# A change to a kernel

A Trainium2 kernel in raw Bass. Each change is traced through the code before it is run; then its result is given, and at the end why.

## The inputs

From the reference program:

~~~python
kernel_name = 'mk_decoder_preln_d4_seqx_r8_326c61'
~~~

The reference program's inputs, by name, type and shape:

~~~text
x: float32 [64, 64, 128]
ctx_1024: float32 [64, 64, 128]
mask_BxS2_ff1: float32 [64, 64]
L0_attn_w_qkv: float32 [128, 384]
L0_attn_w_proj: float32 [128, 128]
L0_attn_b_proj: float32 [128]
L0_xattn_Wq: float32 [128, 128]
L0_xattn_bq: float32 [128]
L0_xattn_Wk: float32 [128, 128]
L0_xattn_bk: float32 [128]
L0_xattn_Wv: float32 [128, 128]
L0_xattn_bv: float32 [128]
L0_xattn_Wo: float32 [128, 128]
L0_xattn_bo: float32 [128]
L0_ffn_W1: float32 [128, 32]
L0_ffn_b1: float32 [32]
L0_ffn_W2: float32 [32, 8]
L0_ffn_b2: float32 [8]
L0_ffn_Wa: float32 [8, 128, 512]
L0_ffn_Wb: float32 [8, 512, 128]
L1_attn_WQ: float32 [1024, 128]
L1_attn_bQ: float32 [1024]
L1_attn_WK: float32 [1024, 128]
L1_attn_bK: float32 [1024]
L1_attn_WV: float32 [1024, 128]
L1_attn_bV: float32 [1024]
L1_attn_WO: float32 [128, 1024]
L1_attn_bO: float32 [128]
L1_attn_Wg: float32 [1024, 128]
L1_attn_bg: float32 [1024]
L1_attn_alpha_logit: float32 [16, 64]
L1_attn_ln_gamma: float32 [128]
L1_attn_ln_beta: float32 [128]
L1_xattn_W_o: float32 [128, 128]
L1_ffn_gate_w: float32 [128, 8]
L1_ffn_sh_gate: float32 [128, 256]
L1_ffn_sh_up: float32 [128, 256]
L1_ffn_sh_down: float32 [256, 128]
L1_ffn_rt_gate: float32 [8, 128, 256]
L1_ffn_rt_up: float32 [8, 128, 256]
L1_ffn_rt_down: float32 [8, 256, 128]
L2_attn_w_in: float32 [128, 512]
L2_attn_b_in: float32 [512]
L2_attn_w_conv: float32 [4, 256]
L2_attn_b_conv: float32 [256]
L2_attn_w_x: float32 [256, 96]
L2_attn_w_dt: float32 [64, 256]
L2_attn_A_log: float32 [256, 16]
L2_attn_D: float32 [256]
L2_attn_w_out: float32 [256, 128]
L2_xattn_Wq_c: float32 [128, 128]
L2_xattn_bq_c: float32 [128]
L2_xattn_Wk_s: float32 [128, 128]
L2_xattn_bk_s: float32 [128]
L2_xattn_Wv_s: float32 [128, 128]
L2_xattn_bv_s: float32 [128]
L2_xattn_Wq_s: float32 [128, 128]
L2_xattn_bq_s: float32 [128]
L2_xattn_Wk_c: float32 [128, 128]
L2_xattn_bk_c: float32 [128]
L2_xattn_Wv_c: float32 [128, 128]
L2_xattn_bv_c: float32 [128]
L2_xattn_Wg: float32 [128, 256]
L2_xattn_bg: float32 [128]
L2_ffn_weight: float32 [128, 128]
L2_ffn_ln_gamma: float32 [128]
L2_ffn_ln_beta: float32 [128]
L3_attn_time_maa_k: float32 [1, 1, 128]
L3_attn_time_maa_v: float32 [1, 1, 128]
L3_attn_time_maa_r: float32 [1, 1, 128]
L3_attn_time_maa_g: float32 [1, 1, 128]
L3_attn_time_decay: float32 [16, 1]
L3_attn_time_faaaa: float32 [16, 1]
L3_attn_Wr: float32 [128, 128]
L3_attn_Wk: float32 [128, 128]
L3_attn_Wv: float32 [128, 128]
L3_attn_Wg: float32 [128, 128]
L3_attn_Wo: float32 [128, 128]
L3_attn_ln_w: float32 [128]
L3_attn_ln_b: float32 [128]
L3_xattn_wq: float32 [128, 1024]
L3_xattn_wk: float32 [128, 1024]
L3_xattn_wv: float32 [128, 1024]
L3_xattn_wo: float32 [1024, 128]
L3_xattn_bo: float32 [128]
L3_xattn_w1: float32 [128, 512]
L3_xattn_b1: float32 [512]
L3_xattn_w2: float32 [512, 128]
L3_xattn_b2: float32 [128]
L3_xattn_ln1_g: float32 [128]
L3_xattn_ln1_b: float32 [128]
L3_xattn_ln2_g: float32 [128]
L3_xattn_ln2_b: float32 [128]
L3_ffn_gate_w: float32 [128, 8]
L3_ffn_gate_b: float32 [8]
L3_ffn_w1: float32 [8, 128, 512]
L3_ffn_b1: float32 [8, 512]
L3_ffn_w2: float32 [8, 512, 128]
L3_ffn_b2: float32 [8, 128]
L3_ffn_ln_g: float32 [128]
L3_ffn_ln_b: float32 [128]
~~~

## The kernel

This version passes the check below. Parts that the changes do not touch are left out, as marked.

~~~python
from contextlib import ExitStack, contextmanager
import concourse.bass as bass
from concourse import mybir
F32 = mybir.dt.float32
I32 = mybir.dt.int32
ALU = mybir.AluOpType
ACT = mybir.ActivationFunctionType
AX = mybir.AxisListType
P = 128
S = 64
D = 128
NT = 4
# ... lines 13 to 23 left out
def semaphores(nc, title, names):
    CNT[0]+=1
    return {n: nc.alloc_semaphore(f"{title}_{CNT[0]}_{n}") for n in names.split()}
# ... lines 27 to 33 left out
class Chain:
    def __init__(self, eng, sem):
        self.eng, self.sem, self.n = eng, sem, 0
    def step(self, ins):
        self.n += 1
        ins.then_inc(self.sem, 1)
        self.eng.wait_ge(self.sem, self.n)
# ... lines 41 to 50 left out
LN_SEMS = "ln_stats ln_mean ln_std ln_rstd ln_xn ln_tr ln_xT "
# ... lines 52 to 111 left out
    for step in steps["before"] + ["v0", "v1"]:
        order[step, 0] = len(order)
    for g in range(NG):
        for step in steps["slots"]:
# ... lines 116 to 118 left out
    for step in ("ot", "y"):
# ... lines 120 to 124 left out
def softmax_attention(nc, title, e, kind, W, mask=None):
    scale = float(HD) ** -0.5
    n = NG * NT
    use = misc_order(kind)
# ... lines 129 to 131 left out
    with block_of(nc, title, names) as (block, s):
# ... lines 133 to 169 left out
        def _(pe):
# ... lines 171 to 198 left out
            def output(g):
                if 0 <= g:
                    project_out(pe, e, bank7("y", g), [(oT, out_w)], None).then_inc(s["misc_mm"], 1)
# ... lines 202 to 285 left out
            for i in range(n):
# ... lines 287 to 295 left out
                if j == 3:
                    output(g - 1)
# ... lines 298 to 318 left out
            output(NG - 1)
# ... lines 320 to 430 left out
        def _(v):
# ... lines 432 to 474 left out
            def residual(g):
                if 0 <= g:
                    v.wait_ge(s["misc_mm"], use["y", g] + 1)
                    if kind is not PLAIN:
                        v.wait_ge(s["xb_done"], g + 1)
                    v.tensor_tensor(e.X(g), e.bank(7), e.X(g), ALU.add).then_inc(s["misc_cp"], 1)
# ... lines 481 to 488 left out
            for i in range(n):
# ... lines 490 to 509 left out
                if j == 3:
                    residual(g - 1)
            back(n - 2)
            back(n - 1)
            residual(NG - 1)
def top_mask(v, own, e, tmp, vals, keep, n, k, parts=P):
    cmp_, eq = tmp[0:parts, 0:n * 64], tmp[0:parts, 512:512 + n * 64]
    shape = [parts, n, 8, 8]
# ... lines 518 to 522 left out
    own.step(v.tensor_tensor(tiles(eq, n), tiles(eq, n), repeat(e.lower[0:parts, :], n), ALU.mult))
# ... lines 524 to 526 left out
E = 8
FC = 4
NG = 8
class PipedNorm:
    def __init__(self, e, s, room, src, dst, eps, dstT=None, bank=None, pre="ln", step=D):
        self.e, self.src, self.dst, self.eps, self.dstT, self.bank = e, src, dst, eps, dstT, bank
        self.step = step
# ... lines 534 to 557 left out
    def offset(self, q, g, nb, raw, sem):
# ... lines 559 to 564 left out
        q.tensor_scalar(nb, nb, -1.0, None, ALU.mult).then_inc(sem, 1)
        q.wait_ge(sem, g + 1)
# ... lines 567 to 621 left out
TN_SEMS = "ln_stats ln_mean ln_var ln_rstd ln_xn ln_tr ln_xT ln_xn2 ln_own "
def norm_sems(pre):
    return " ".join(f"{pre}_{n}" for n in "stats mean var rstd xn tr xT".split()) + " "
PN_SEMS = "ln_stats ln_mean ln_var ln_rstd ln_xn ln_tr ln_xT "
# ... lines 626 to 628 left out
        self.arena, self.at = arena, 0
# ... lines 630 to 679 left out
def zone_ffn(nc, e, W):
# ... lines 681 to 685 left out
    with block_of(nc, "zone_ffn", names) as (block, s):
# ... lines 687 to 697 left out
        lg, keep, count, pad, ends, offs, pos, here = (small[:, i * E:(i + 1) * E] for i in range(8))
# ... lines 699 to 704 left out
        before, total = e.bank(5)[0:NS, 0:E], e.bank(5)[:, E:2 * E]
# ... lines 706 to 975 left out
class Places:
# ... lines 977 to 979 left out
        self.oh, self.tot, self.cum, self.one = (room.take(n) for _ in range(4))
# ... lines 981 to 984 left out
    def count(self, pe, before, total):
# ... lines 986 to 1016 left out
def top1_ffn(nc, e, W):
# ... lines 1018 to 1024 left out
    with block_of(nc, "top1_ffn", names) as (block, s):
# ... lines 1026 to 1030 left out
        at = Places(e, s, room, W, NG * NT, T)
# ... lines 1032 to 1040 left out
        lg_ps, before, total = e.bank(6)[:, 0:NG * NT * E], e.bank(5)[:, 0:256], e.bank(5)[:, 256:512]
# ... lines 1042 to 1070 left out
        def _(pe):
# ... lines 1072 to 1131 left out
            at.count(pe, before, total)
# ... lines 1133 to 1194 left out
        def _(v):
# ... lines 1196 to 1214 left out
            def gated(g):
                for c in range(IC):
                    v.wait_ge(s["silu_done"], IC * g + c + 1)
                    v.wait_ge(s["gu_mm"], 2 * IC * g + 2 * c + 2)
                    if g >= 2:
                        v.wait_ge(s["down_mm"], g - 1)
                    v.tensor_tensor(act(g)[:, c * GT:(c + 1) * GT], e.bank(2 + c), sil(g)[:, c * GT:(c + 1) * GT],
                                    ALU.mult).then_inc(s["act_done"], 1)
# ... lines 1223 to 1251 left out
            for g in range(NG):
                scaled(g)
                gated(g)
# ... lines 1255 to 1272 left out
def top2_ffn(nc, e, W, out):
# ... lines 1274 to 1279 left out
    with block_of(nc, "top2_ffn", names) as (block, s):
# ... lines 1281 to 1289 left out
        at = Places(e, s, room, W, C, T)
# ... lines 1291 to 1299 left out
        lg_ps, before, total = e.bank(6)[:, 0:n * E], e.bank(4), e.bank(5)
# ... lines 1301 to 1338 left out
        def _(pe):
# ... lines 1340 to 1380 left out
            at.count(pe, before, total)
# ... lines 1382 to 1457 left out
        def _(v):
# ... lines 1459 to 1464 left out
            def first_of(values, top, sem=None):
# ... lines 1466 to 1538 left out
def decay_attention(nc, e, W):
# ... lines 1540 to 1542 left out
    with block_of(nc, "decay_attention", names) as (block, s):
# ... lines 1544 to 1548 left out
        at = room.pair(GT)
        og = lambda k: og_all[:, (k % ring) * GT:(k % ring + 1) * GT]
        @block.tensor
        def _(pe):
# ... lines 1553 to 1597 left out
            def output(g, k):
                pe.wait_ge(s["og_done"], WC * (g + 1))
                pe.wait_ge(s["q_done"], min(k + 2, n))
                project_out(pe, e, e.bank(0), [(og(WC * g + c), W("WO")[:, c * D:(c + 1) * D]) for c in range(WC)],
                            None).then_inc(s["y_mm"], 1)
            ln.turn(pe, 0)
            project(0)
            for k in range(n):
# ... lines 1606 to 1610 left out
                if c == 0 and g >= 1:
                    output(g - 1, k)
# ... lines 1613 to 1615 left out
            output(NG - 1, n - 1)
# ... lines 1617 to 1640 left out
        def _(v):
# ... lines 1642 to 1671 left out
            def gated(k):
                v.wait_ge(s["o_mm"], k + 1)
                v.wait_ge(s["g_done"], k + 1)
                if k >= ring:
                    v.wait_ge(s["y_mm"], (k - ring) // WC + 1)
                v.tensor_tensor(og(k).rearrange("p (n b t) -> p b n t", b=2, t=S), halves(e.bank(6, 2)),
                                gate(k).rearrange("p (n b t) -> p b n t", b=2, t=S), ALU.mult).then_inc(s["og_done"], 1)
            def residual(g):
                v.wait_ge(s["y_mm"], g + 1)
                v.wait_ge(s["x_res"], g + 1)
                v.tensor_tensor(e.X(g), e.bank(0), e.X(g), ALU.add).then_inc(s["x_done"], 1)
# ... lines 1683 to 1688 left out
            for k in range(n):
# ... lines 1690 to 1693 left out
                gated(k)
                if c == 0 and g >= 1:
                    residual(g - 1)
                if c == 1 and g + 1 < NG:
                    ln.stats(v, g + 1)
            residual(NG - 1)
def attention_mlp_order():
    one, two = {}, {}
    for step in ("ctx", "xn"):
        one[step, 0] = len(one)
# ... lines 1704 to 1723 left out
def norm_attention_mlp(nc, e, W):
# ... lines 1725 to 1729 left out
    with block_of(nc, "norm_attention_mlp", names) as (block, s):
# ... lines 1731 to 1748 left out
        def _(pe):
# ... lines 1750 to 1758 left out
            def turn(out, src, sem, g):
                for j in range(NT):
                    pe.wait_ge(sem, NT * g + j + 1)
# ... lines 1762 to 1807 left out
            def output(k):
                g, c = k // WC, k % WC
                pe.wait_ge(s["og_done"], k + 1)
                if c == 0 and g >= 1:
                    pe.wait_ge(s["x2_done"], g)
                for j in range(NT):
                    o = e.bank(7)[:, j * P:(j + 1) * P]
                    ins = pe.matmul(o, og(k)[:, j * P:(j + 1) * P], W("wo")[:, c * D:(c + 1) * D],
                                    start=(c == 0 and j == 0), stop=(c == WC - 1 and j == NT - 1))
                ins.then_inc(s["y_mm"], 1)
# ... lines 1818 to 1833 left out
            for k in range(n):
# ... lines 1835 to 1843 left out
                if k >= 2:
                    output(k - 2)
# ... lines 1846 to 1856 left out
            output(n - 2)
            output(n - 1)
# ... lines 1859 to 1862 left out
        def _(a):
# ... lines 1864 to 1904 left out
            def mlp_act(g):
                for f in range(FC):
                    bank, use, sem = ((0, use0, "b0"), (1, use1, "b1"))[f % 2]
                    a.wait_ge(s[sem + "_mm"], use["up", FC * g + f] + 1)
                    a.activation(hid[:, f * GT:(f + 1) * GT], e.bank(bank), ACT.Gelu, bias=W("b1")[:, f:f + 1]
                                 ).then_inc(s[sem + "_cp"], 1)
# ... lines 1911 to 1943 left out
        def _(p_):
            def residual(g):
                p_.wait_ge(s["x2_done"], g + 1)
                p_.tensor_tensor(e.X(g), x2, e.X(g), ALU.add).then_inc(s["x2_sum"], 1)
                p_.wait_ge(s["x2_sum"], g + 1)
                p_.tensor_tensor(tiles(e.X(g)), tiles(e.X(g)), repeat(W("b2"), NT), ALU.add).then_inc(s["x_sum"], 1)
# ... lines 1950 to 1954 left out
            for k in range(n):
# ... lines 1956 to 1960 left out
                if c == 2 and g >= 1:
                    l2.rstd(p_, g - 1)
                    residual(g - 1)
# ... lines 1964 to 1966 left out
            residual(NG - 1)
# ... lines 1968 to 1976 left out
            def normed(x, k):
                _, total, factor, out, bank = norms[x]
                v.wait_ge(s[x + "_root"], k + 1)
                v.tensor_scalar(total(k), total(k), 1e-12, None, ALU.max).then_inc(s[x + "_max"], 1)
                v.wait_ge(s[x + "_max"], k + 1)
                if k >= 2:
                    v.wait_ge(s[x + "n_done"], k - 1)
                v.reciprocal(factor(k), total(k)).then_inc(s[x + "_rec"], 1)
                v.wait_ge(s[x + "_rec"], k + 1)
                if k >= 2:
                    if x == "k":
                        v.wait_ge(s["m_mm"], k - 1)
                    else:
                        v.wait_ge(s["b0_mm"], use0["q", k - 2] + 1)
                v.tensor_tensor(tiles(out(k), 8), tiles(e.bank(bank), 8), spread(factor(k), S), ALU.mult
                                ).then_inc(s[x + "n_done"], 1)
            def attended(g):
                v.wait_ge(s["y_mm"], WC * (g + 1))
                v.wait_ge(s["xb_done"], g + 1)
                if g >= 1:
                    v.wait_ge(s["x2_sum"], g)
                v.tensor_tensor(x2, e.bank(7), xn(g), ALU.add).then_inc(s["x2_done"], 1)
                v.wait_ge(s["x2_done"], g + 1)
                l2.stats(v, g)
            def mlp_in(g):
                if g >= 1:
                    v.wait_ge(s["b1_mm"], use1["turn", g - 1] + 1)
                l2.scale(v, g)
            def mlp_out(g):
                v.wait_ge(s["b1_mm"], use1["down", g] + 1)
                v.wait_ge(s["x_sum"], g + 1)
                v.tensor_tensor(e.X(g), e.bank(1), e.X(g), ALU.add).then_inc(s["b1_cp"], 1)
            def context_stats(g):
                v.wait_ge(s["c_in"], 16 * (g + 1))
                lc.stats(v, g)
            def context_scale(g):
                if g >= 1:
                    v.wait_ge(s["b0_mm"], use0["ctx", g - 1] + 1)
                lc.scale(v, g)
            def second_scale(g):
                if g >= 1:
                    v.wait_ge(s["b0_mm"], use0["xn", g - 1] + 1)
                v.wait_ge(s["ln_own"], 5 * (g + 1))
                ln.scale2(v, g)
            context_stats(0)
            ln.stats(v, 0)
            context_scale(0)
            second_scale(0)
            ln.scale(v, 0)
            for x in "kq":
                sums(x, 0)
                normed(x, 0)
            for k in range(n):
                g, c = k // WC, k % WC
                if c == 2 and g >= 1:
                    attended(g - 1)
                if k + 1 < n:
                    for x in "kq":
                        sums(x, k + 1)
                        normed(x, k + 1)
                if c == 0 and g + 1 < NG:
                    context_stats(g + 1)
                if c == 1 and g + 1 < NG:
                    context_scale(g + 1)
                    ln.stats(v, g + 1)
                if c == 3 and g >= 1:
                    mlp_in(g - 1)
                if c == 4 and g + 1 < NG:
                    second_scale(g + 1)
                if c == 5 and g + 1 < NG:
                    ln.scale(v, g + 1)
                if c == 7 and g >= 1:
                    mlp_out(g - 1)
            attended(NG - 1)
            mlp_in(NG - 1)
            mlp_out(NG - 1)
def ssm_order():
    use = {}
    for step, g in [(x, 0) for x in "ln m0 m1 cv0 cv1 m2 m3 dt bc d0 d1".split()] + [(x, 1) for x in "ln m0 m1".split()]:
        use[step, g] = len(use)
# ... lines 2057 to 2066 stand in the diff
                use[step, g + 2] = len(use)
    use["y", NG - 1] = len(use)
    return use
def state_space(nc, e, W):
    N = 16
    M = NG * N
    use = ssm_order()
    names = PN_SEMS + ("zeroed misc_mm misc_cp taps_done u_done res_done hi_done parts_own bc_parts relu_done sp_own sp_done "
                       "nb_raw nb_done dl_done du_done b_mm c_mm b_cp a_done bu_done hs_done hc_done acc_mm yo_done yr_done")
    with block_of(nc, "state_space", names) as (block, s):
        room = Room(e.arena)
        u_b, res_b, delta_b, du_b = (room.pair(2 * GT) for _ in range(4))
        u, res, delta, du = (lambda g, c, t=t: t(g)[:, c * GT:(c + 1) * GT] for t in (u_b, res_b, delta_b, du_b))
        bs = room.pair(GT)
        bu_t, hs_t, hc_t = (room.take(4 * GT) for _ in range(3))
        bu, hs, hc = (lambda m, c, t=t: t[:, (2 * (m % 2) + c) * GT:(2 * (m % 2) + c + 1) * GT] for t in (bu_t, hs_t, hc_t))
        xp_all, raw_u = room.take(2 * NB * (S + 3)), room.take(2 * GT)
        taps = lambda c, i: (e.pq, e.pk2)[c][:, i * P:(i + 1) * P]
        xp = lambda c: tiles(xp_all[:, c * NB * (S + 3):(c + 1) * NB * (S + 3)], NB)
        xn, xnT, small = room.take(GT), room.take(GT), room.take(GT)
        dts, rest = small[0:64, :], small[64:96, :]
        bcp = lambda g: e.bcp[:, (g % 2) * GT:(g % 2 + 1) * GT]
        misc = e.bank(7)
        at, cbank, bbank, acc = (lambda c: e.bank(c)), (lambda m: e.bank(2 + m % 2)), e.bank(4), (lambda c: e.bank(5 + c))
        ln = PipedNorm(e, s, room, e.X, lambda g: xn, 1e-5)
        nb = room.pair(NT)
        @block.tensor
        def _(pe):
            def take(step, g):
                if use[step, g] >= 1:
                    pe.wait_ge(s["misc_cp"], use[step, g])
            def turn(g):
                take("ln", g)
                for j in range(NT):
                    pe.wait_ge(s["ln_xn"], NT * g + j + 1)
                    ins = pe.transpose(misc[:, j * P:(j + 1) * P], xn[:, j * D:(j + 1) * D], e.ident)
                ins.then_inc(s["misc_mm"], 1)
            def channels(step, g):
                m = int(step[1])
                take(step, g)
                pe.wait_ge(s["misc_cp"], use["ln", g] + 1)
                pe.matmul(misc, W("w_in")[:, m * P:(m + 1) * P], xnT, start=True, stop=True).then_inc(s["misc_mm"], 1)
            def convolve(c, g, which):
                if which[0] == 0:
                    take(("cv0", "cv1")[c], g)
                    pe.wait_ge(s["misc_cp"], use[("m0", "m1")[c], g] + 1)
                    if g == 0:
                        pe.wait_ge(s["taps_done"], 1)
                for i in which:
                    ins = pe.matmul(tiles(misc, NB), taps(c, i), xp(c)[:, :, i:i + S],
                                    start=(i == 0), stop=(i == 3))
                if which[-1] == 3:
                    ins.then_inc(s["misc_mm"], 1)
            def projected(step, g):
                k, lo, p0 = {"dt": (64, 0, 0), "bc": (32, 64, 64)}[step]
                take(step, g)
                pe.wait_ge(s["u_done"], 2 * (g + 1))
                for c in range(2):
                    ins = pe.matmul(misc[p0:p0 + k, :], W("w_x")[:, c * 96 + lo:c * 96 + lo + k], u(g, c),
                                    start=(c == 0), stop=(c == 1))
                ins.then_inc(s["misc_mm"], 1)
            def step_size(step, g):
                c = int(step[1])
                take(step, g)
                pe.wait_ge(s["misc_cp"], use["dt", g] + 1)
                pe.matmul(misc, W("w_dt")[:, c * P:(c + 1) * P], dts, start=True, stop=True).then_inc(s["misc_mm"], 1)
            def output(g):
                take("y", g)
                pe.wait_ge(s["yr_done"], 2 * (g + 1))
                project_out(pe, e, misc, [(u(g, c), W("w_out")[:, c * D:(c + 1) * D]) for c in range(2)],
                            None).then_inc(s["misc_mm"], 1)
            def row_of(out, g, row):
                return pe.matmul(out, e.sel[:, row:row + 1].broadcast_to([96, P]), bcp(g), start=True, stop=True)
            def b_row(m):
                if m < M:
                    pe.wait_ge(s["bc_parts"], m // N + 1)
                    if m >= 1:
                        pe.wait_ge(s["b_cp"], m)
                    row_of(bbank, m // N, m % N).then_inc(s["b_mm"], 1)
            def c_row(m):
                if m < M:
                    pe.wait_ge(s["bc_parts"], m // N + 1)
                    if m >= 2:
                        pe.wait_ge(s["hc_done"], 2 * m - 2)
                    row_of(cbank(m), m // N, N + m % N).then_inc(s["c_mm"], 1)
            def accumulate(m, c):
                if m >= 0:
                    g, k = m // N, m % N
                    if k == 0 and g >= 1:
                        pe.wait_ge(s["yo_done"], 2 * (g - 1) + c + 1)
                    pe.wait_ge(s["hc_done"], 2 * m + c + 1)
                    pe.matmul(acc(c), e.ident, hc(m, c), start=(k == 0), stop=(k == N - 1)).then_inc(s["acc_mm"], 1)
            turn(0)
            channels("m0", 0)
            channels("m1", 0)
            for c in range(2):
                convolve(c, 0, range(4))
            channels("m2", 0)
            channels("m3", 0)
            projected("dt", 0)
            projected("bc", 0)
            step_size("d0", 0)
            step_size("d1", 0)
            b_row(0)
            b_row(1)
            c_row(0)
            turn(1)
            channels("m0", 1)
            channels("m1", 1)
            for m in range(M):
                g, k = m // N, m % N
                accumulate(m - 1, 0)
# ... lines 2179 to 2191 stand in the diff
                        step_size(("d0", "d1")[k - 9], g + 1)
                if g + 2 < NG:
                    if k == 13:
                        turn(g + 2)
                    if k in (14, 15):
                        channels(("m0", "m1")[k - 14], g + 2)
            accumulate(M - 1, 0)
            accumulate(M - 1, 1)
            output(NG - 1)
        @block.scalar
        def _(a):
            def have(step, g):
                a.wait_ge(s["misc_mm"], use[step, g] + 1)
            def copy_ln(g):
                have("ln", g)
                if g >= 1:
                    a.wait_ge(s["misc_mm"], use["m3", g - 1] + 1)
                a.activation(xnT, misc, ACT.Copy).then_inc(s["misc_cp"], 1)
            def scale(g):
                a.wait_ge(s["nb_done"], g + 1)
                if g >= 1:
                    a.wait_ge(s["misc_mm"], use["ln", g - 1] + 1)
                ln.scale_act(a, g, nb(g))
            def channels(c, g):
                have(("m0", "m1")[c], g)
                if g == 0:
                    a.wait_ge(s["zeroed"], 1)
                else:
                    a.wait_ge(s["misc_mm"], use[("cv0", "cv1")[c], g - 1] + 1)
                a.activation(xp(c)[:, :, 3:3 + S], tiles(misc, NB), ACT.Identity,
                             bias=W("b_in")[:, c:c + 1]).then_inc(s["misc_cp"], 1)
            def raw(step, g):
                c = int(step[-1]) % 2
                have(step, g)
                if step[0] == "c":
                    if g >= 1:
                        a.wait_ge(s["u_done"], 2 * g)
                    out, bias = raw_u[:, c * GT:(c + 1) * GT], W("b_conv")[:, c:c + 1]
                else:
                    if g >= 2:
                        a.wait_ge(s["yr_done"], 2 * (g - 1))
                    out, bias = res(g, c), W("b_in")[:, 2 + c:3 + c]
                a.activation(out, misc, ACT.Identity, bias=bias).then_inc(s["misc_cp"], 1)
            def silus(g):
                a.wait_ge(s["misc_cp"], use["m3", g] + 1)
                if g >= 2:
                    a.wait_ge(s["misc_mm"], use["y", g - 2] + 1)
                a.activation(u_b(g), raw_u, ACT.Silu).then_inc(s["u_done"], 2)
                a.activation(res_b(g), res_b(g), ACT.Silu).then_inc(s["res_done"], 1)
            def copy_dt(g):
                have("dt", g)
                if g >= 1:
                    a.wait_ge(s["misc_mm"], use["d1", g - 1] + 1)
                a.activation(dts, misc[0:64, :], ACT.Copy).then_inc(s["misc_cp"], 1)
            def high_part(g):
                have("bc", g)
                if g >= 2:
                    a.wait_ge(s["b_mm"], N * (g - 1))
                    a.wait_ge(s["c_mm"], N * (g - 1))
                a.activation(bcp(g)[0:32, :], misc[64:96, :], ACT.Copy).then_inc(s["hi_done"], 1)
            def step_size(c, g):
                have(("d0", "d1")[c], g)
                if g >= 2:
                    a.wait_ge(s["bu_done"], 2 * N * (g - 1))
                    a.wait_ge(s["a_done"], 2 * N * (g - 1))
                a.activation(delta(g, c), misc, ACT.Relu).then_inc(s["relu_done"], 1)
                a.activation(du(g, c), misc, ACT.Abs).then_inc(s["misc_cp"], 1)
                if c == 1:
                    a.wait_ge(s["misc_cp"], use["d1", g] + 1)
                    a.activation(du_b(g), du_b(g), ACT.Exp, scale=-1.0).then_inc(s["sp_own"], 1)
            def softplus(g):
                a.wait_ge(s["sp_own"], g + 1)
                a.activation(du_b(g), du_b(g), ACT.Ln, bias=1.0).then_inc(s["sp_done"], 1)
            def copy_b(m):
                if m < M:
                    a.wait_ge(s["b_mm"], m + 1)
                    if m >= 2:
                        a.wait_ge(s["bu_done"], 2 * (m - 1))
                    a.activation(bs(m), bbank, ACT.Copy).then_inc(s["b_cp"], 1)
            def decay(m, c):
                if m < M:
                    g, k = m // N, m % N
                    if m >= 1:
                        a.wait_ge(s["hs_done"], 2 * (m - 1) + c + 1)
# ... lines 2276 to 2282 stand in the diff
            copy_ln(0)
            channels(0, 0)
            channels(1, 0)
            for step in ("cv0", "cv1", "m2", "m3"):
                raw(step, 0)
            silus(0)
            copy_dt(0)
            high_part(0)
            step_size(0, 0)
            step_size(1, 0)
            softplus(0)
            copy_b(0)
            decay(0, 0)
            decay(0, 1)
            copy_b(1)
            scale(1)
            copy_ln(1)
            channels(0, 1)
            channels(1, 1)
            for m in range(M):
                g, k = m // N, m % N
                decay(m + 1, 0)
                copy_b(m + 2)
                decay(m + 1, 1)
                if g + 1 < NG:
                    if k in (1, 3):
                        raw(("cv0", "cv1")[k // 2], g + 1)
                    if k in (5, 6):
                        raw(("m2", "m3")[k - 5], g + 1)
                    if k == 6:
                        silus(g + 1)
                    if k == 7:
                        copy_dt(g + 1)
                    if k == 8:
                        high_part(g + 1)
                    if k in (9, 10):
                        step_size(k - 9, g + 1)
                    if k == 11:
                        softplus(g + 1)
                if g + 2 < NG:
                    if k == 12:
                        scale(g + 2)
                    if k == 13:
                        copy_ln(g + 2)
                    if k in (14, 15):
                        channels(k - 14, g + 2)
        @block.gpsimd
        def _(q):
            def inputs(m):
                if m < M:
                    g, k = m // N, m % N
# ... lines 2334 to 2387 stand in the diff
                v.wait_ge(s["hi_done"], g + 1)
                if g >= 1:
                    v.wait_ge(s["bc_parts"], g)
                v.tensor_tensor(rest, misc[64:96, :], bcp(g)[0:32, :], ALU.subtract).then_inc(s["misc_cp"], 1)
            def scan(m, c):
                v.wait_ge(s["a_done"], 2 * m + c + 1)
                v.wait_ge(s["bu_done"], 2 * m + c + 1)
                if m >= 2:
                    v.wait_ge(s["hc_done"], 2 * (m - 2) + c + 1)
                v.tensor_tensor_scan(hs(m, c), at(c), bu(m, c), 0.0, ALU.mult, ALU.add).then_inc(s["hs_done"], 1)
            def contribute(m, c):
                if m >= 0:
                    v.wait_ge(s["hs_done"], 2 * m + c + 1)
                    v.wait_ge(s["c_mm"], m + 1)
                    if m >= 2:
                        v.wait_ge(s["acc_mm"], 2 * (m - 2) + c + 1)
                    v.tensor_tensor(hc(m, c), hs(m, c), cbank(m), ALU.mult).then_inc(s["hc_done"], 1)
            def skipped(g):
                for c in range(2):
                    v.wait_ge(s["acc_mm"], 2 * N * g + 2 * N - 1 + c)
                    v.scalar_tensor_tensor(out=u(g, c), in0=u(g, c), scalar=W("D")[:, c:c + 1], in1=acc(c),
                                           op0=ALU.mult, op1=ALU.add).then_inc(s["yo_done"], 1)
            def residual(g):
                v.wait_ge(s["misc_mm"], use["y", g] + 1)
                v.tensor_tensor(e.X(g), misc, e.X(g), ALU.add).then_inc(s["misc_cp"], 1)
            for c in range(2):
                v.memset(tiles(at(c), NB)[:, :, 0:1], 0.0)
            v.memset(xp_all, 0.0).then_inc(s["zeroed"], 1)
            ln.stats(v, 0)
            ln.stats(v, 1)
            for c in range(2):
                for i in range(4):
                    ins = v.tensor_scalar(taps(c, i), e.ident, W("w_conv")[:, 4 * c + i:4 * c + i + 1], None, ALU.mult)
            ins.then_inc(s["taps_done"], 1)
            below_high(0)
            for m in range(M):
# ... lines 2424 to 2431 stand in the diff
                    below_high(g + 1)
                scan(m, 1)
# ... lines 2434 to 2439 stand in the diff
def dual_use(step, g):
    return {"p": 2 * g, "gate": 2 * g + 1}[step]
def dual_attention(nc, e, W):
    scale = float(D) ** -0.5
    names = PN_SEMS + ("pr_mm pr_cp v_mm v_cp s_mm s_max s_sub ex_done p_sum p_rec p_done b5_mm b5_cp o_mm o_cp d_done "
                       "zz_done z_done hb_done zt_mm x_done")
    with block_of(nc, "dual_attention", names) as (block, s):
        room = Room(e.arena)
        xn_b, xnT = room.pair(GT), room.take(GT)
        pr_b, vv_b, p_b, pt_b, o_b = (room.pair(4 * GT), room.pair(1024), room.pair(GT), room.pair(GT), room.pair(2 * GT))
        gate, d, z = room.pair(GT), room.pair(GT), room.pair(GT)
        mx, sm, hb = room.pair(8), room.pair(8), room.take(1)
        pr = lambda g, i: pr_b(g)[:, i * GT:(i + 1) * GT]
        o = lambda g, i: o_b(g)[:, i * GT:(i + 1) * GT]
        ln = PipedNorm(e, s, room, e.X, xn_b, 1e-5, dstT=lambda g: xnT)
        @block.tensor
        def _(pe):
            def bank01(u):
                if u >= 2:
                    pe.wait_ge(s["pr_cp"], u - 1)
                return e.bank(u % 2)
            def turn(g):
                out = bank01(5 * g)
                for j in range(NT):
                    pe.wait_ge(s["ln_xn"], NT * g + j + 1)
                    ins = pe.transpose(out[:, j * P:(j + 1) * P], xn_b(g)[:, j * D:(j + 1) * D], e.ident)
                ins.then_inc(s["pr_mm"], 1)
            def project(g):
                pe.wait_ge(s["pr_cp"], 5 * g + 1)
                for i, (w, src) in enumerate((("Wq_c", xnT), ("Wk_s", e.CT(g)), ("Wq_s", e.CT(g)), ("Wk_c", xnT))):
                    pe.matmul(bank01(5 * g + 1 + i), W(w), src, start=True, stop=True).then_inc(s["pr_mm"], 1)
                if g >= 1:
                    pe.wait_ge(s["v_cp"], g)
                if g >= 3:
                    pe.wait_ge(s["x_done"], g - 2)
                for b in range(NB):
                    for i, (w, src) in enumerate((("Wv_s", e.CT(g)), ("Wv_c", xnT))):
                        ins = pe.matmul(e.bank(2, 2)[i * S:(i + 1) * S, b * D:(b + 1) * D], src[:, b * S:(b + 1) * S],
                                        W(w), start=True, stop=True)
                ins.then_inc(s["v_mm"], 1)
            def scores(g):
                pe.wait_ge(s["pr_cp"], 5 * g + 5)
                if g >= 1:
                    pe.wait_ge(s["s_sub"], g)
                for j in range(NT):
                    for i in range(2):
                        for b2 in range(2):
                            col = slice((2 * j + b2) * S, (2 * j + b2 + 1) * S)
                            ins = pe.matmul(e.bank(4)[b2 * S:(b2 + 1) * S, (2 * j + i) * S:(2 * j + i + 1) * S],
                                            pr(g, 2 * i)[:, col], pr(g, 2 * i + 1)[:, col], start=True, stop=True)
                ins.then_inc(s["s_mm"], 1)
            def turn_p(g):
                pe.wait_ge(s["p_done"], g + 1)
                if g >= 1:
                    pe.wait_ge(s["b5_cp"], dual_use("p", g))
                transpose_group(pe, e, e.bank(5), p_b(g)).then_inc(s["b5_mm"], 1)
            def outs(g):
                pe.wait_ge(s["b5_cp"], dual_use("p", g) + 1)
                pe.wait_ge(s["v_cp"], g + 1)
                if g >= 1:
                    pe.wait_ge(s["o_cp"], 2 * g)
                for b in range(NB):
                    for i in range(2):
                        rows = slice(i * S, (i + 1) * S)
                        ins = pe.matmul(e.bank(6 + i)[:, b * S:(b + 1) * S], vv_b(g)[rows, b * D:(b + 1) * D],
                                        pt_b(g)[rows, b * S:(b + 1) * S], start=True, stop=True)
                ins.then_inc(s["o_mm"], 1)
            def gates(g):
                pe.wait_ge(s["o_cp"], 2 * (g + 1))
                pe.wait_ge(s["b5_cp"], dual_use("gate", g))
                for i in range(2):
                    ins = pe.matmul(e.bank(5), W("Wg")[:, i * D:(i + 1) * D], o(g, i), start=(i == 0), stop=(i == 1))
                ins.then_inc(s["b5_mm"], 1)
            def turn_z(g):
                pe.wait_ge(s["z_done"], g + 1)
                pe.wait_ge(s["v_cp"], min(g + 3, NG))
                if g >= NG - 2:
                    pe.wait_ge(s["x_done"], g)
                transpose_group(pe, e, e.bank(2), z(g)).then_inc(s["zt_mm"], 1)
            turn(0)
# ... lines 2520 to 2538 left out
        def _(a):
# ... lines 2540 to 2571 left out
            def gated(g):
                a.wait_ge(s["b5_mm"], dual_use("gate", g) + 1)
                if g >= 2:
                    a.wait_ge(s["zz_done"], g - 1)
                a.activation(gate(g), e.bank(5), ACT.Tanh, bias=hb, scale=0.5).then_inc(s["b5_cp"], 1)
# ... lines 2577 to 2581 left out
            for g in range(NG):
                if g >= 1:
                    gated(g - 1)
# ... lines 2585 to 2595 left out
            gated(NG - 1)
# ... lines 2597 to 2615 left out
        def _(v):
# ... lines 2617 to 2642 left out
            def residual(g):
                v.wait_ge(s["zt_mm"], g + 1)
                v.tensor_tensor(e.X(g), e.bank(2), e.X(g), ALU.add).then_inc(s["x_done"], 1)
# ... lines 2646 to 2648 left out
            for g in range(NG):
# ... lines 2650 to 2655 left out
                if g >= 1:
                    residual(g - 1)
            mixed(NG - 1)
            residual(NG - 1)
# ... lines 2660 to 2754 left out
    zero, one = {}, {}
    for step, g in (("ln", 0), ("r", 0), ("k", 0), ("gate", 0), ("ln", 1)):
# ... lines 2757 to 2769 left out
    for step, g in (("out", NG - 2), ("turn", NG - 1), ("out", NG - 1)):
        one[step, g] = len(one)
    return zero, one
def rwkv_attention(nc, e, W):
# ... lines 2774 to 2777 left out
    with block_of(nc, "rwkv_attention", names) as (block, s):
# ... lines 2779 to 2783 left out
        vbd, rbd, at, var = room.pair(2 * GT), room.pair(1024), room.pair(1024), room.pair(64)
# ... lines 2785 to 2788 left out
        def _(pe):
# ... lines 2790 to 2851 left out
            def output(g):
                out = bank1("out", g)
                for j in range(NT):
                    for h in range(2):
                        for b2 in range(2):
                            rows = slice(b2 * S, (b2 + 1) * S)
                            ins = pe.matmul(out[rows, j * D:(j + 1) * D], yT[rows, j * P + h * S:j * P + (h + 1) * S],
                                            W("Wo")[rows, h * D:(h + 1) * D], start=(h == 0), stop=(h == 1))
                ins.then_inc(s["b1_mm"], 1)
# ... lines 2861 to 2867 left out
            for i in range(n):
# ... lines 2869 to 2872 left out
                if j == 0 and g >= 2:
                    output(g - 2)
# ... lines 2875 to 2884 left out
            output(NG - 2)
            turn_y(NG - 1)
            output(NG - 1)
        @block.scalar
        def _(a):
# ... lines 2890 to 2916 left out
            def gated(g):
                a.wait_ge(s["b0_mm"], use0["gate", g] + 1)
                if g >= 2:
                    a.wait_ge(s["yg_done"], g - 1)
                a.activation(gate(g), e.bank(0), ACT.Gelu).then_inc(s["b0_cp"], 1)
# ... lines 2922 to 2935 left out
            gated(0)
            copy_ln(1)
            for i in range(n):
# ... lines 2939 to 2944 left out
                if j == 2 and g + 1 < NG:
                    copy_v(g + 1)
                    gated(g + 1)
# ... lines 2948 to 2955 left out
        def _(q):
# ... lines 2957 to 2968 left out
            def gated(g):
                q.wait_ge(s["yb_done"], g + 1)
                q.wait_ge(s["b0_cp"], use0["gate", g] + 1)
                q.tensor_tensor(yn, yn, gate(g), ALU.mult).then_inc(s["yg_done"], 1)
# ... lines 2973 to 2979 left out
            for i in range(n):
# ... lines 2981 to 2987 left out
                if j == 2 and g >= 1:
                    gated(g - 1)
            scaled(NG - 1)
            gated(NG - 1)
        @block.vector
        def _(v):
# ... lines 2994 to 3025 left out
            def residual(g):
                v.wait_ge(s["b1_mm"], use1["out", g] + 1)
                v.tensor_tensor(e.X(g), e.bank(1), e.X(g), ALU.add).then_inc(s["b1_cp"], 1)
# ... lines 3029 to 3045 left out
            for i in range(n):
# ... lines 3047 to 3054 left out
                if j == 1 and g >= 2:
                    residual(g - 2)
# ... lines 3057 to 3065 left out
            residual(NG - 2)
            normed(NG - 1)
            residual(NG - 1)
# ... lines 3069 to 3118 left out
def clear(nc, e, *parts):
    with block_of(nc, "clear", "zeroed") as (block, s):
        @block.vector
        def _(v):
            for t in parts:
# ... lines 3124 to 3139 left out
def decoder(nc, drams, packs, aps, out):
    x, ctx_rows, mask = aps["x"], aps["ctx"], aps["mask"]
    with ExitStack() as stack:
        def sb(name, n):
            return stack.enter_context(nc.sbuf_tensor(name, [P, n], F32))
# ... lines 3145 to 3196 left out
        e.bcp = stack.enter_context(nc.sbuf_tensor("bcp", [96, 2 * GT], BF16))[:, :]
# ... lines 3198 to 3257 left out
def kernel(**inputs):
# ... lines 3259 to 3261 left out
    I = {k: np.asarray(v) for k, v in inputs.items()}
# ... lines 3263 to 3324 left out
    one = np.ones((P, 1), np.float32)
# ... lines 3326 to 3345 left out
    for name, parts in packs_in.items():
        places, at = {}, 0
        for key, a in parts.items():
# ... lines 3349 to 3351 left out
        for key, a in parts.items():
# ... lines 3353 to 3385 left out
~~~

## The check

Each version is built for the chip and then run in the instruction-level simulator with its race detector on. The run must end, and the outputs must be finite and agree with the reference within bounds. A version can fail by a data race, a semaphore race, a deadlock, NaN or inf, wrong values, a read of memory that it has not written, or a refusal by the build. The simulator fills memory that was never written with NaN and refuses most reads of bytes that still belong to an earlier tile. The race detector takes semaphore waits and drains, with what follows from them, as order. Queue order serves between TensorE's matmuls and transposes, except in the row-tile case below; on another engine it does not order a compute instruction's write after an earlier compute instruction's read, whatever the distance. It also counts as data races, when nothing orders them, two engines on one PSUM bank and 32-partition quadrant, reads included; two matmuls from different row tiles of one tiling mode into one bank and quadrant; and two Pool instructions in which different Q7 cores both read or both write the same 16 partitions, the cores being counted from each operand's start partition. A wait on an engine's compute instruction covers its earlier compute instructions. Most reads of SBUF or PSUM bytes last written under another tensor's name are refused, padding included.

## Change 1, to the kernel above

~~~diff
--- before.py
+++ after.py
@@ -2057,10 +2057,12 @@
     for g in range(NG):
         if g + 1 < NG:
             use["cv0", g + 1], use["cv1", g + 1] = len(use), len(use) + 1
+        if g + 1 < NG:
+            use["m2", g + 1], use["m3", g + 1] = len(use), len(use) + 1
         if g >= 1:
             use["y", g - 1] = len(use)
         if g + 1 < NG:
-            for step in "m2 m3 dt bc d0 d1".split():
+            for step in "dt bc d0 d1".split():
                 use[step, g + 1] = len(use)
         if g + 2 < NG:
             for step in "ln m0 m1".split():
@@ -2179,13 +2181,14 @@
                 b_row(m + 2)
                 c_row(m + 1)
                 accumulate(m - 1, 1)
-                if k == 4 and g >= 1:
-                    output(g - 1)
                 if g + 1 < NG:
                     if k < 4:
                         convolve(k // 2, g + 1, ((0, 1), (2, 3))[k % 2])
                     if k in (5, 6):
                         channels(("m2", "m3")[k - 5], g + 1)
+                if k == 6 and g >= 1:
+                    output(g - 1)
+                if g + 1 < NG:
                     if k in (7, 8):
                         projected(("dt", "bc")[k - 7], g + 1)
                     if k in (9, 10):
@@ -2276,7 +2279,7 @@
                     else:
                         a.wait_ge(s["zeroed"], 1)
                     if k == 0:
-                        a.wait_ge(s["dl_done"], g + 1)
+                        a.wait_ge(s["dl_done"], 2 * g + c + 1)
                     a.activation(tiles(at(c), NB)[:, :, 1:S], tiles(delta(g, c), NB)[:, :, 1:S], ACT.Exp,
                                  scale=e.aneg[:, c * N + k:c * N + k + 1]).then_inc(s["a_done"], 1)
             scale(0)
@@ -2334,54 +2337,74 @@
                     q.wait_ge(s["b_cp"], m + 1)
                     for c in range(2):
                         if k == 0:
-                            q.wait_ge(s["du_done"], g + 1)
+                            q.wait_ge(s["du_done"], 2 * g + c + 1)
                         if m >= 2:
                             q.wait_ge(s["hs_done"], 2 * (m - 2) + c + 1)
                         q.tensor_tensor(bu(m, c), du(g, c), bs(m), ALU.mult).then_inc(s["bu_done"], 1)
-            def step_size(g):
-                q.wait_ge(s["relu_done"], 2 * (g + 1))
+            def step_size(g, c):
+                q.wait_ge(s["relu_done"], 2 * g + c + 1)
                 q.wait_ge(s["sp_done"], g + 1)
-                q.tensor_tensor(delta_b(g), delta_b(g), du_b(g), ALU.add).then_inc(s["dl_done"], 1)
-                q.wait_ge(s["dl_done"], g + 1)
+                q.tensor_tensor(delta(g, c), delta(g, c), du(g, c), ALU.add).then_inc(s["dl_done"], 1)
+            def stepped_input(g, c):
+                q.wait_ge(s["dl_done"], 2 * g + c + 1)
                 q.wait_ge(s["u_done"], 2 * (g + 1))
-                q.tensor_tensor(du_b(g), delta_b(g), u_b(g), ALU.mult).then_inc(s["du_done"], 1)
-            def gated(g):
+                q.tensor_tensor(du(g, c), delta(g, c), u(g, c), ALU.mult).then_inc(s["du_done"], 1)
+            def gated(g, c):
                 q.wait_ge(s["res_done"], g + 1)
-                q.wait_ge(s["yo_done"], 2 * (g + 1))
-                q.tensor_tensor(u_b(g), u_b(g), res_b(g), ALU.mult).then_inc(s["yr_done"], 2)
-            def parts(g, sem, count):
+                q.wait_ge(s["yo_done"], 2 * g + c + 1)
+                q.tensor_tensor(u(g, c), u(g, c), res(g, c), ALU.mult).then_inc(s["yr_done"], 1)
+            def middle(g, sem, count):
                 q.wait_ge(s[sem], count)
-                mid, low = bcp(g)[32:64, :], bcp(g)[64:96, :]
                 q.wait_ge(s["misc_cp"], use["bc", g] + 1)
                 if g >= 2:
                     q.wait_ge(s["b_mm"], N * (g - 1))
                     q.wait_ge(s["c_mm"], N * (g - 1))
-                q.tensor_copy(mid, rest).then_inc(s["parts_own"], 1)
+                q.tensor_copy(bcp(g)[32:64, :], rest).then_inc(s["parts_own"], 1)
                 q.tensor_copy(e.bcm, rest).then_inc(s["parts_own"], 1)
                 q.wait_ge(s["parts_own"], 3 * g + 2)
+            def below_middle(g, sem, count):
+                q.wait_ge(s[sem], count)
                 q.tensor_tensor(rest, rest, e.bcm, ALU.subtract).then_inc(s["parts_own"], 1)
                 q.wait_ge(s["parts_own"], 3 * g + 3)
-                q.tensor_copy(low, rest).then_inc(s["bc_parts"], 1)
+            def lowest(g, sem, count):
+                q.wait_ge(s[sem], count)
+                q.tensor_copy(bcp(g)[64:96, :], rest).then_inc(s["bc_parts"], 1)
                 q.wait_ge(s["bc_parts"], g + 1)
             for g in range(2):
                 ln.rstd(q, g)
                 ln.offset(q, g, nb(g), s["nb_raw"], s["nb_done"])
-            parts(0, "ln_rstd", 2)
-            step_size(0)
+            middle(0, "ln_rstd", 2)
+            below_middle(0, "parts_own", 2)
+            lowest(0, "parts_own", 3)
+            for c in range(2):
+                step_size(0, c)
+            for c in range(2):
+                stepped_input(0, c)
             inputs(0)
             for m in range(M):
                 g, k = m // N, m % N
+                if g + 1 < NG:
+                    if k == 15:
+                        stepped_input(g + 1, 1)
                 inputs(m + 1)
-                if k == 2 and g >= 1:
-                    gated(g - 1)
-                if k == 12 and g + 1 < NG:
-                    step_size(g + 1)
-                if k == 9 and g + 1 < NG:
-                    parts(g + 1, "bu_done", 2 * (m + 2))
+                if k in (2, 3) and g >= 1:
+                    gated(g - 1, k - 2)
+                if g + 1 < NG:
+                    if k == 9:
+                        middle(g + 1, "bu_done", 2 * (m + 2))
+                    if k == 10:
+                        below_middle(g + 1, "bu_done", 2 * (m + 2))
+                    if k == 11:
+                        lowest(g + 1, "bu_done", 2 * (m + 2))
+                    if k in (12, 13):
+                        step_size(g + 1, k - 12)
+                    if k == 14:
+                        stepped_input(g + 1, 0)
                 if k == 8 and g + 2 < NG:
                     ln.rstd(q, g + 2)
                     ln.offset(q, g + 2, nb(g + 2), s["nb_raw"], s["nb_done"])
-            gated(NG - 1)
+            for c in range(2):
+                gated(NG - 1, c)
         @block.vector
         def _(v):
             def below_high(g):
@@ -2424,8 +2447,6 @@
                 g, k = m // N, m % N
                 if k == 1 and g >= 1:
                     skipped(g - 1)
-                if k == 5 and g >= 1:
-                    residual(g - 1)
                 scan(m, 0)
                 contribute(m - 1, 1)
                 if k == 9 and g + 1 < NG:
@@ -2434,6 +2455,8 @@
                 contribute(m, 0)
                 if g + 2 < NG and k == 7:
                     ln.stats(v, g + 2)
+                if k == 7 and g >= 1:
+                    residual(g - 1)
             contribute(M - 1, 1)
             skipped(NG - 1)
             residual(NG - 1)
~~~

### Trace

1. Hunks in order.
   - `ssm_order`: the entries m2, m3 of g+1 move ahead of `y` of g-1. This governs `misc_mm` and `misc_cp` on bank 7.
   - PE loop: `output(g - 1)` moves from k=4 to k=6, after `channels("m3")`.
   - ACT `decay`: the k=0 wait becomes `dl_done >= 2*g + c + 1`.
   - Pool: `step_size`, the du product and `gated` split per channel. `parts` splits into `middle`, `below_middle` and `lowest` at k=9, 10, 11. The steps sit at k=12, 13, 14 and at the head of 15.
   - DVE: `residual(g - 1)` moves from before `scan(m, 0)` at k=5 to the end of the k=7 slot.

2. Numbering. The tuple `len(use), len(use) + 1` is evaluated before either store, so it gives two successive numbers.
   - The prologue takes 0 to 13.
   - g=0: cv 14, 15; m2 16; m3 17; dt 18; bc 19; d0 20; d1 21; ln/m0/m1 of group 2 22 to 24.
   - g=1: cv 25, 26; m2 27; m3 28; y0 29; dt 30; bc 31; d0 32; d1 33; ln/m0/m1 34 to 36.
   - g=6: cv 85, 86; m2 87; m3 88; y5 89; dt to d1 90 to 93, no ln.
   - g=7: y6 94, then y7 95.
   PE issue order in g=1 is convolve k=0..3, m2 at 5, m3 and then output at 6, dt at 7, bc at 8, d0 and d1 at 9 and 10, then turn, m0, m1. It equals the numbers. In g=7 only output(6) at k=6 runs, then output(7) after the loop: 94, 95.

3. Can two increments of `misc_cp` meet one wait? Use 29 is written after `take` waits `misc_cp >= 29`, which is ACT's copy of m3 (the 29th). The DVE residual waits `misc_mm >= 30` and makes 30. PE dt then waits 30. The bank has one user at a time, and each copy is enabled only by the previous one through PE. Bank 7 is therefore never touched by PE while ACT or DVE reads it.

4. Does ACT hang at k=6? It runs decay(7,0), copy_b(8), decay(7,1), `raw("m3", 2)`, then `silus(2)`, which waits `misc_mm >= use["y", 0] + 1` = 30. Output(0) needs `misc_cp` 29, from the raw m3 ahead of silus on ACT, and `yr_done >= 2`. The latter comes from Pool at k=2 and 3, fed by `skipped(0)` on DVE at k=1. None of these depends on silus. The wait is met.

5. Does PE at k=7 hang? Dt waits `misc_cp >= 30`, hence the residual at the end of DVE slot 7. Before it DVE needs:
   - a(7), from ACT slot 6 ahead of silus;
   - bu(7), from Pool slot 6, whose b_cp is from ACT slot 5;
   - c_mm(7), from `c_row(m + 1)` in PE slot 6, ahead of output;
   - acc_mm(5,0), from PE slot 6. `contribute(6, 1)` needs acc_mm(4,1), from PE slot 5.
   PE's own accumulate(6,1) in slot 7 needs contribute(6,1), which stands before the residual in DVE slot 7 and waits for nothing from dt. There is no cycle. `ln.stats(v, 4)`-style calls now precede the residual; their body is left out, but they touch group g+2 and the residual touches X(g-1).
   Then `copy_dt` (ACT 7), bc (PE 8), `high_part` (ACT 8), `below_high` (DVE 9), `middle` (Pool 9) and d0 (PE 9) follow forward. DVE slot 9 needs a(9,0) from ACT slot 8 only.

6. Is u overwritten too early? `silus(g+1)` writes the buffer of g-1. Its last readers are output(g-1), covered by the `y` wait, and gated, covered because output waited `yr_done >= 2g`. `raw` m2/m3 write res of the same parity after `yr_done >= 2*(g - 1)` in its own numbering. For group 2 that is 2, both channels of gated(0), now one increment each. The move to k=3 for channel 1 still precedes ACT's k=5, and Pool slots 2 and 3 wait for nothing later than b_cp(4) and hs(2). The count closes exactly.

7. Gated per channel: `yo_done >= 2*g + c + 1` matches skipped's one increment per c. Channel 1's u may be written by DVE while Pool works on channel 0, in different columns `c * GT`. `res_done` covers the whole res pair. After the loop gated(7,0) and gated(7,1) bring `yr_done` to 16, which output(7) waits for.

8. `dl_done` counts: step_size(0,0) gives 1, (0,1) gives 2; group 1 gives 3 and 4. `decay` at m=0 waits 1 for c=0 and 2 for c=1; at m=16, 3 and 4. Delta(g, c) has its last write before. Every later k follows these waits on ACT.

9. In-place hazards on Pool. `stepped_input` overwrites du(g,c), read by `step_size(g, c)`. The wait `dl_done >= 2*g + c + 1` orders the write after that read. ACT's Ln in du is ordered by `sp_done` in step_size. Reading u: `u_done >= 2*(g + 1)` is given by silus at slot 6. `skipped` of that group later writes u after acc_mm, which follows hs, bu and thus Pool's earlier products.

10. `inputs` at k=0 waits `du_done >= 2*g + c + 1`. In slot 15, stepped_input(g+1,1) stands before `inputs(m + 1)`, so the wait can be met: at m=15, 3 came from slot 14 and 4 from the head of 15. Inputs(0) follows both prologue products. For the last group no step is issued, and inputs(128) is skipped by `m < M`.

11. Reuse of delta and du by ACT at k=9, 10: for group 2 it waits `bu_done >= 32` and `a_done >= 32`. All Pool reads of group 0's du and delta are in front of the 32nd bu increment. The moved du product at slot 14/15 also precedes its group's first bu.

12. Split residues. For g+1=1, `middle` at m=9 waits `bu_done >= 22`; inputs(10) makes 22. It makes parts_own 4, 5 and waits 3*1+2=5. `below_middle` makes 6 and waits 6; `lowest` reads rest after that. In the prologue the counts are 2 and 3. Writing rest follows both copies through the 3g+2 wait. DVE's next write of rest waits `bc_parts >= g`, now from slot 11, and occurs a group later. PE reads of bcp two groups back are covered by middle's `b_mm`/`c_mm` waits, which stand earlier on the same queue than lowest. b_row(16) at PE slot 14 waits `bc_parts >= 2`, from Pool slot 11, whose inputs(12) needs only b_cp from ACT slot 10.

13. Pool core rule: rest is always read and written from partition 64. bcp rows 32:64 and 64:96 are disjoint bytes, each with the same start as before. The per-channel operands of step_size, stepped_input and gated are whole-partition slices of 128, so the cores keep their own partitions. All are in SBUF, legal for GpSimd.

14. Weighing. The riskiest new access is silus(g+1) over u(g-1) just after the later output. It is closed by `a.wait_ge(s["misc_mm"], use["y", g - 2] + 1)`, with raw m3 ahead of it so no cycle arises. The late residual is closed by dt's `take`. Arithmetic is unchanged. The forecast is a pass, with small doubt left for the omitted PipedNorm bodies.

Verdict before the run: it passes the check (chance of passing: 90 in 100).

### Result

The version passed the check. It also gave the right result on a Trainium2 chip.

## Why change 1 passed

A near version failed with a data race:

~~~text
RaceCondition: Serialization hazard (Pool instruction with Q7 core 0 reading SBUF partitions 64-79 then Pool instruction with Q7 core 4 reading SBUF partitions 64-79): the earlier instruction is Pool instruction #723 and engine Pool is only synchronized with Pool instructions through #722 when the current instruction issues; two Q7 cores both reading, or both writing, the same 16 SBUF partitions at the same time can corrupt data and hang the Pool engine (seen on trn2 hardware). Make the Pool engine wait for the earlier instruction's completion before it issues the current one.
Earlier instruction:
[cut]
~~~

From that version to this one:

~~~diff
--- before.py
+++ after.py
@@ -2354,5 +2354,6 @@
                 q.wait_ge(s["yo_done"], 2 * g + c + 1)
                 q.tensor_tensor(u(g, c), u(g, c), res(g, c), ALU.mult).then_inc(s["yr_done"], 1)
-            def middle(g):
+            def middle(g, sem, count):
+                q.wait_ge(s[sem], count)
                 q.wait_ge(s["misc_cp"], use["bc", g] + 1)
                 if g >= 2:
@@ -2361,16 +2362,19 @@
                 q.tensor_copy(bcp(g)[32:64, :], rest).then_inc(s["parts_own"], 1)
                 q.tensor_copy(e.bcm, rest).then_inc(s["parts_own"], 1)
-            def below_middle(g):
                 q.wait_ge(s["parts_own"], 3 * g + 2)
+            def below_middle(g, sem, count):
+                q.wait_ge(s[sem], count)
                 q.tensor_tensor(rest, rest, e.bcm, ALU.subtract).then_inc(s["parts_own"], 1)
-            def lowest(g):
                 q.wait_ge(s["parts_own"], 3 * g + 3)
+            def lowest(g, sem, count):
+                q.wait_ge(s[sem], count)
                 q.tensor_copy(bcp(g)[64:96, :], rest).then_inc(s["bc_parts"], 1)
+                q.wait_ge(s["bc_parts"], g + 1)
             for g in range(2):
                 ln.rstd(q, g)
                 ln.offset(q, g, nb(g), s["nb_raw"], s["nb_done"])
-            middle(0)
-            below_middle(0)
-            lowest(0)
+            middle(0, "ln_rstd", 2)
+            below_middle(0, "parts_own", 2)
+            lowest(0, "parts_own", 3)
             for c in range(2):
                 step_size(0, c)
@@ -2388,9 +2392,9 @@
                 if g + 1 < NG:
                     if k == 9:
-                        middle(g + 1)
+                        middle(g + 1, "bu_done", 2 * (m + 2))
                     if k == 10:
-                        below_middle(g + 1)
+                        below_middle(g + 1, "bu_done", 2 * (m + 2))
                     if k == 11:
-                        lowest(g + 1)
+                        lowest(g + 1, "bu_done", 2 * (m + 2))
                     if k in (12, 13):
                         step_size(g + 1, k - 12)
~~~

The fragile place is the split of `parts`, because the Q7 cores are counted from the operand's start partition. `rest` is `small[64:96, :]`, so core 0 reads partitions 64-79. The operands of the products in `inputs` and `stepped_input` and of the sum in `step_size` start at 0, so there core 4 reads 64-79. The checker rule, stated by the message, wants a completion wait between two such Pool instructions, and queue order does not give one.

This version fences each piece on both sides. Before the pieces in the loop stands `q.wait_ge(s[sem], count)` with `bu_done` at `2 * (m + 2)`, so `inputs(m + 1)` has completed. After them stand the waits on `parts_own` at `3 * g + 2` and `3 * g + 3`, and `q.wait_ge(s["bc_parts"], g + 1)`. In the passing kernel the one block `parts` had the entry wait and the last wait, and nothing ran in between.

The near version lacked the entry waits, had the `parts_own` waits only at the head of the next piece, and had no `bc_parts` wait. Its message names core 0 reading first and core 4 second, so a missing exit wait was met. The likely pair is the copy in `lowest(0)` before `step_size(0, 0)`; the message does not name the pair. The missing entry waits by themselves were not run.

The trace in hindsight. The forecast was right. Steps 2 to 11 settle the bank 7 order, the per-channel counts and the absence of a cycle. The deciding place was only partly closed. Step 12 recounts `bu_done >= 22` and the `parts_own` waits but uses them for data order, and step 13 compares starts only with the old code. Neither sets a start of 64 against a start of 0, nor cites the `bc_parts` exit wait.

False words: step 5, "needs a(9,0) from ACT slot 8 only": `scan` also waits `bu_done`, from Pool slot 8. Step 12, "needs only b_cp from ACT slot 10": `inputs(12)` also waits `hs_done` at 21 and 22. Both extra waits look backward, so no cycle follows.

Steps 5 and 14 leave the `PipedNorm` bodies open; the pass settles that for the checker.

To carry over. When a block of Pool instructions whose operands start at partition 64 is split and interleaved with Pool work starting at partition 0, check for a completion wait at both the entry and the exit of every piece, even where no data is shared.
